# A change to a kernel

A Trainium2 kernel in raw Bass. Each change is traced through the code before it is run; then its result is given, and at the end why.

## The inputs

The reference program's inputs, by name, type and shape:

~~~text
x: float32 [8, 128, 512]
ctx_4096: float32 [8, 128, 512]
fside_Bx32xSxS2_0: float32 [8, 32, 128, 128]
mask_BxSxS2_bk0: bool [8, 128, 128]
L0_attn_up_w: float32 [128, 512]
L0_attn_gate_w: float32 [128, 512]
L0_attn_local_point: float32 [128]
L0_attn_local_approx_output: float32 [512, 128]
L0_attn_fuse_weight: float32 [512, 128, 6]
L0_attn_discount_factor: float32 [6]
L0_attn_ffn_gate_w: float32 [1248, 512]
L0_attn_ffn_up_w: float32 [1248, 512]
L0_attn_ffn_down_w: float32 [512, 1248]
L0_xattn_Wq: float32 [512, 4096]
L0_xattn_Wk: float32 [512, 4096]
L0_xattn_Wv: float32 [512, 4096]
L0_xattn_Wo: float32 [4096, 512]
L0_ffn_W_org: float32 [512, 512]
L0_ffn_lora_down: float32 [8, 512, 64]
L0_ffn_lora_up: float32 [8, 64, 512]
L0_ffn_lora_keys: float32 [8, 128]
L0_ffn_Wq: float32 [128, 512]
L1_attn_qkv_w: float32 [12288, 512]
L1_attn_out_w: float32 [512, 4096]
L1_attn_gate_w: float32 [4096, 512]
L1_attn_norm_w: float32 [4096]
L1_xattn_Wq: float32 [512, 512]
L1_xattn_Wk: float32 [512, 128]
L1_xattn_Wv: float32 [512, 128]
L1_xattn_Wo: float32 [512, 512]
L1_ffn_weight_q3: int8 [8192, 12]
L1_ffn_weight_norm: float32 [8192, 1]
L1_ffn_bias: float32 [512]
~~~

## The kernel

This version passes the check below. Parts that the changes do not touch are left out, as marked.

~~~python
import numpy as np
import concourse.bass as bass
from concourse import mybir
from contextlib import ExitStack
FP32 = mybir.dt.float32
F32R = mybir.dt.float32r
I32 = mybir.dt.int32
U8 = mybir.dt.uint8
ACT = mybir.ActivationFunctionType
ALU = mybir.AluOpType
AX = mybir.AxisListType
P = 128
B, S, D = 8, 128, 512
T = B * S
KC = D // P
HALF = T // 2
HB = B // 2
NSLOT, PIECE = 5, 1024
TAYLOR = 7
FG = 5
FPAD = FG * 256
HG = 16
E, R = 8, 64
KVH, GQ, HD = 8, 4, 16
EPS = 1e-5
MASKED = 1e30
PJ_PER = dict(ln=B, taylor=4, ffn=FG * 8, l0x=HG * 16, l0f=2 * B, l1a=HG * 20, l1xv=4, l1f=4)
# ... lines 28 to 34 stand in the diff
             ("V", 2), ("T", 3), ("F", 3), ("O", 2), ("V", 3), ("F", 4), ("S", 0), ("O", 3), ("F", 5), ("F", 6),
             ("F", 7)]
L1A_STEPS = [("F", 0), ("V", 0), ("F", 1), ("O", 0), ("V", 1), ("F", 2), ("O", 1), ("V", 2), ("F", 3), ("O", 2),
             ("V", 3), ("F", 4), ("O", 3), ("F", 5), ("S", 0), ("F", 6), ("F", 7), ("F", 8), ("F", 9)]
def halves(engine, groups, half, tail=True):
    last = groups - 1
    half((0, 0), None)
    with engine.Fori(0, last) as i:
        half((i, 1), (i, 0))
# ... lines 44 to 47 left out
def starts(order, per):
    at, out = 0, {}
    for name in order:
        out[name] = at
        at += per["ln" if name[:2] == "ln" else name]
    return out
PJ = starts(PJ_ORDER, PJ_PER)
HI = starts(PJ_ORDER, {k: v if k in ("ln", "l1f") else 0 for k, v in PJ_PER.items()})
OU = starts(OU_ORDER, OU_PER)
SC = dict(l0x=0, l1a=HG * B, l1x=2 * HG * B)
# ... lines 58 to 64 stand in the diff
    ffn=[1, 1, 1],
    l0x={3: 1, 4: 1, 0: 1 + FG, 1: 1 + FG},
    l0f={2: 1 + FG, 3: 1 + HG, 4: 1 + HG, 0: 1 + FG + HG, 1: 1 + FG + HG},
    l0f_up=2 + FG,
    l1a={3: 2 + HG, 4: 2 + HG, 0: 2 + FG + HG, 1: 2 + FG + HG, 2: 3 + FG},
    l1x={3: 2 + 2 * HG, 4: 2 + 2 * HG, 0: 2 + FG + 2 * HG, 1: 2 + FG + 2 * HG, 2: 3 + FG + HG},
    l1x_o=3 + 2 * HG,
)
L0X_SLOTS, L0F_SLOTS, L1A_SLOTS = (3, 4, 0, 1), (2, 3, 4, 0, 1), (3, 4, 0, 1, 2)
def build(nc, a):
    ctx = ExitStack()
    with ctx:
# ... lines 77 to 80 left out
        def sem(name):
            return ctx.enter_context(nc.semaphore(name))
        RAW = sb("raw", [P, NSLOT, PIECE])
        WH = sb("w_hi", [P, NSLOT, PIECE], F32R)
        WL = sb("w_lo", [P, NSLOT, PIECE], F32R)
        X = sb("x", [P, B, D])
        XTH = sb("xt_hi", [P, KC, T], F32R)
        XTL = sb("xt_lo", [P, KC, T], F32R)
        with ExitStack() as shared:
            KW = shared.enter_context(nc.sbuf_tensor("keys_whole", [P, 2, T], FP32))
        CH = sb("ctx_hi", [P, KC, T], F32R)
        CL = sb("ctx_lo", [P, KC, T], F32R)
# ... lines 93 to 99 left out
        AH = sb("act_hi", [P, NA], F32R)
# ... lines 101 to 105 left out
        AL = sb("act_lo", [P, NA], F32R)
# ... lines 107 to 117 left out
        PR = sb("probs", [P, 4, 512])
        DT = sb("decay", [P, 256])
        IDN = sb("identity", [P, P])
        BIAS = sb("bias", [P, D])
        Q3 = sb("q3_packed", [P, 4, 16 * 3], I32)
        QN = sb("q3_norm", [P, 4, 16])
# ... lines 124 to 126 left out
        ST = sb("bn_stats", [P, B, 6])
        MV = sb("bn_mean_var", [P, B, 2])
        VE = sb("var_eps", [P, B])
        SD = sb("std", [P, B])
        RS = sb("rstd", [P, B])
        LP = sb("local_point", [P, 1])
        DC = sb("discount", [P, 6])
        CE = sb("coef_exp", [P, 6])
        MX = sb("row_max", [P, 4, 4])
        NM = sb("neg_max", [P, 4, 4])
# ... lines 137 to 140 left out
        KEYS = sb("lora_keys", [P, E])
        with ExitStack() as shared:
            QI = shared.enter_context(nc.sbuf_tensor("q3_int", [P, 4, 64, 3], I32))
        LQ = sb("lora_wq", [P, KC, P])
        SEL = sb("expert_rows", [E, KC, P])
# ... lines 146 to 151 left out
        LCR = sb("lora_coef_rows", [P, KC, B])
        NW = sb("norm_w", [P, 2 * HG])
        ONE = sb("one", [P, 1])
        BM = sb("block_mask", [P, 2])
        SS = sb("mean_sq", [P, B])
        SSD = sb("mean_sq_std", [P, B])
        YR = sb("y_scale", [P, B])
        pj = [psum("pj0"), psum("pj1")]
        sc = [psum("sc0"), psum("sc1")]
# ... lines 161 to 168 stand in the diff
        w_ready = [sem(f"w_ready{s}") for s in range(NSLOT)]
        dve_gate = sem("dve_gate")
        c_in, c_hi, c_ready = [sem("c_in0"), sem("c_in1")], sem("c_hi"), sem("c_ready")
        passed = sem("passed")
        ln_stat, ln_aggr, ln_var, ln_std, ln_rstd, ln_x = (sem(n) for n in
            ("ln_stat", "ln_aggr", "ln_var", "ln_std", "ln_rstd", "ln_x"))
        lt_full, lt_hi, lt_done = sem("lt_full"), sem("lt_hi"), sem("lt_done")
        pj_full, pj_hi, pj_done = sem("pj_full"), sem("pj_hi"), sem("pj_done")
        ou_full, x_done = sem("ou_full"), sem("x_done")
        sc_full, sc_done = sem("sc_full"), sem("sc_done")
        tp_full, tp_done = sem("tp_full"), sem("tp_done")
        pv_full, ct_hi, pv_done = sem("pv_full"), sem("ct_hi"), sem("pv_done")
        ce_ready, ta_d, ta_k, ta_t, ta_hi, ta_lo = (sem(n) for n in
            ("ce_ready", "ta_d", "ta_k", "ta_t", "ta_hi", "ta_lo"))
        ff_sg, ff_hi, ff_lo = (sem(n) for n in ("ff_sg", "ff_hi", "ff_lo"))
        m_ready, fm_ready = sem("m_ready"), [sem("fm_ready0"), sem("fm_ready1")]
        sx_nm, sx_exp, sx_sm, sx_rc, sx_pn = (sem(n) for n in ("sx_nm", "sx_exp", "sx_sm", "sx_rc", "sx_pn"))
        lf_pe, lf_v, lf_a, lf_hi, lf_lo = (sem(n) for n in
            ("lf_pe", "lf_v", "lf_a", "lf_hi", "lf_lo"))
        la_ssq = sem("la_ssq")
        y_zero, la_sg, la_gt, la_sqa, la_gfhi, la_gflo = (
            sem(n) for n in ("y_zero", "la_sg", "la_gt", "la_sqa", "la_gfhi", "la_gflo"))
        la_ss, la_v, la_a, la_y = sem("la_ss"), sem("la_v"), sem("la_a"), sem("la_y")
        pads_zero, pad_ready, on_done = sem("pads_zero"), sem("pad_ready"), sem("on_done")
        kr_full, kr_out, kx_ready, q_full, q_out = (sem(n) for n in ("kr_full", "kr_out", "kx_ready", "q_full", "q_out"))
        gs_full, lx_nm, lx_exp, lx_sum, lx_rc, lx_pn, tn_full, tn_out, pg_full, lx_on = (sem(n) for n in
            ("gs_full", "lx_nm", "lx_exp", "lx_sum", "lx_rc", "lx_pn", "tn_full", "tn_out", "pg_full", "lx_on"))
        dq, w_deq, bias_added = sem("dq"), sem("w_deq"), sem("bias_added")
        def f32(ap):
            return ap.bitcast(FP32)
# ... lines 199 to 221 left out
        SG = PR[:, 0, :]
        def part(t, j):
            return t[:, j // 2, (j % 2) * 256:(j % 2 + 1) * 256]
        def score(j):
            return sc[j // 2][:, (j % 2) * 256:(j % 2 + 1) * 256]
        def turned_probs(j):
            return tp[:, (j % 2) * 256:(j % 2 + 1) * 256]
        def nth(base, i, per, j):
            return i * per + (base + j), (base + j) % 2
        taylor_banks = [[ou[0], ou[1], sc[0], sc[1]], [tp, pv, ou[0], ou[1]]]
        key_banks = [[sc[0], sc[1]], [pv, tp]]
# ... lines 233 to 239 stand in the diff
                if not isinstance(k, int) or k > 0:
                    sp.wait_ge(w_ready[s], k)
                sp.dma_start(RAW[:, s, :], src).then_inc(w_in[s], 16)
            def load_ctx(c):
# ... lines 244 to 255 stand in the diff
                load(s, SLOT["ffn"][s], a["ffn_w"][0, s])
            def load_l0x(i, n):
                s = L0X_SLOTS[n]
                src = a["l0x_w"][i, n] if isinstance(i, int) else a["l0x_w"][bass.ds(i, 1), n].rearrange("a p n -> (a p) n")
                load(s, i + SLOT["l0x"][s], src)
            def load_sides(i):
                for hf in range(2):
                    sp.wait_ge(sx_nm, i * B + (hf + 1) * HB)
                    src = a["side"][i, hf] if isinstance(i, int) else a["side"][bass.ds(i, 1), hf].rearrange("a p n -> (a p) n")
                    sp.dma_start(FS[:, hf].rearrange("p b h s -> p (b h s)"), src).then_inc(fs_in[hf], 16)
            sp.wait_ge(ta_lo, 2 * TAYLOR)
# ... lines 267 to 270 left out
            with sp.Fori(1, FG) as i:
                for s in range(3):
                    load(s, i + SLOT["ffn"][s], a["ffn_w"][bass.ds(i, 1), s].rearrange("a p n -> (a p) n"))
            load_ctx(2)
            load_ctx(3)
            sp.wait_ge(c_ready, KC)
            load(2, SLOT["l0f"][2], a["l0f_w"][0])
            with sp.Fori(0, HG - 1) as i:
# ... lines 279 to 286 left out
            for n in range(1, 5):
                load(L0F_SLOTS[n], SLOT["l0f"][L0F_SLOTS[n]], a["l0f_w"][n])
            load(2, SLOT["l0f_up"], a["l0f_w"][NSLOT])
            with sp.Fori(0, HG) as i:
                for n, s in enumerate(L1A_SLOTS):
                    load(s, i + SLOT["l1a"][s], a["l1a_w"][bass.ds(i, 1), n].rearrange("a p n -> (a p) n"))
                sp.wait_ge(sc_done, i * B + 2 + SC["l1a"])
                sp.dma_start(DT[:], a["decay"][bass.ds(i, 1)].rearrange("a p n -> (a p) n")).then_inc(dt_in, 16)
            for n, s in enumerate((3, 4, 0, 1, 2)):
                load(s, SLOT["l1x"][s], a["l1x_w"][n])
            load(3, SLOT["l1x_o"], a["l1x_w"][NSLOT])
            for b in range(B):
                sp.wait_ge(x_done, OU["l1f"] + b + 1)
                sp.dma_start(a["out"][b], X[:, b, :]).then_inc(out_done, 16)
            sp.wait_ge(out_done, 16 * B)
        @block.gpsimd
        def _(pool):
# ... lines 304 to 307 left out
            def split_lo(s, k):
                pool.wait_ge(w_hi[s], k + 1)
                pool.tensor_tensor(WL[:, s, :], RAW[:, s, :], f32(WH[:, s, :]), ALU.subtract).then_inc(w_ready[s], 1)
            def split(s, k, free=None):
                pool.wait_ge(w_in[s], k * 16 + 16)
                hold(*([free] if free else []))
                pool.tensor_tensor(WH[:, s, :], RAW[:, s, :], ONE[:].broadcast_to((P, PIECE)), ALU.mult).then_inc(w_hi[s], 1)
                pool.wait_ge(w_hi[s], k + 1)
                pool.tensor_tensor(WL[:, s, :], RAW[:, s, :], f32(WH[:, s, :]), ALU.subtract).then_inc(w_ready[s], 1)
            def split_ctx():
                for c in range(KC):
                    src = FSF[:, (c % 2) * T:(c % 2 + 1) * T]
                    pool.wait_ge(c_in[c % 2], 16 * (c // 2 + 1))
                    pool.tensor_tensor(CH[:, c, :], src, ONE[:].broadcast_to((P, T)), ALU.mult).then_inc(c_hi, 1)
# ... lines 322 to 331 stand in the diff
                split(0, i + SLOT["ffn"][0], (pj_full, i * 8 + (PJ["ffn"] - 1)))
                split(1, i + SLOT["ffn"][1], (pj_full, i * 8 + PJ["ffn"]))
                split(2, i + SLOT["ffn"][2], (ou_full, i * B + OU["ffn"]))
            split_ctx()
            def add_masks(i):
                for hf in range(2):
                    pool.wait_ge(fs_in[hf], i * 16 + 16)
                    for h in range(2):
                        pool.tensor_tensor(FS[:, hf, :, h, :], FS[:, hf, :, h, :], M[:, hf * HB:(hf + 1) * HB, :],
                                           ALU.add).then_inc(fm_ready[hf], 1)
            pool.wait_ge(ln_x, 2 * B)
            split(0, SLOT["l0x"][0], (pj_full, PJ["l0x"]))
            pool.wait_ge(m_ready, 1)
            add_masks(0)
            split(1, SLOT["l0x"][1])
            split(2, SLOT["l0f"][2], (ou_full, OU["l0x"]))
            with pool.Fori(1, HG) as i:
                for s in L0X_SLOTS[:3]:
                    split_lo(s, i + SLOT["l0x"][s])
                add_masks(i)
                split_lo(1, i + SLOT["l0x"][1])
# ... lines 353 to 357 left out
            pool.wait_ge(ln_x, 3 * B)
# ... lines 359 to 361 left out
            split(3, SLOT["l1a"][3], (pj_full, PJ["l0f"] + B))
            split(4, SLOT["l1a"][4], (pj_full, PJ["l0f"] + 2 * B))
            split(0, SLOT["l1a"][0])
            pool.wait_ge(ln_x, 4 * B)
            split(1, SLOT["l1a"][1], (ou_full, OU["l0f"] + B))
            split(2, SLOT["l1a"][2])
# ... lines 368 to 371 left out
            def both_heads(hf):
                at = slice(hf * HB, (hf + 1) * HB)
                pool.wait_ge(la_sqa, (HG - 1) * B + (hf + 1) * HB + 2)
                pool.tensor_tensor(SQ[:, at, 0:S], SQ[:, at, 0:S], SQ[:, at, S:2 * S], ALU.add).then_inc(la_ssq, 1)
# ... lines 376 to 381 left out
            def block_keys(n):
# ... lines 383 to 386 left out
                pool.tensor_tensor(KX[:, n % 2, :].rearrange("p (j s) -> p j s", j=2),
                                   KW[:, part, b * S:(b + 1) * S].unsqueeze(1).broadcast_to((P, 2, S)),
                                   BM[:].unsqueeze(2).broadcast_to((P, 2, S)), ALU.mult).then_inc(kx_ready, 1)
            def pad_values(b):
                if b >= 2:
                    pool.wait_ge(pg_full, 2 * (b - 1))
                for part in range(2):
                    v = V1 + b * P + part * 64
                    dst = pads(b)[:, part * P:(part + 1) * P].rearrange("p (k w) -> p k w", w=2 * HD)
                    pool.tensor_tensor(dst[:, :, part * HD:(part + 1) * HD],
                                       AF[:, v:v + 64].rearrange("p (k w) -> p k w", w=HD),
                                       ONE[:].unsqueeze(2).broadcast_to((P, KG, HD)), ALU.mult).then_inc(pad_ready, 1)
            def normalise(n, g):
                pool.wait_ge(lx_rc, n * KG + g + 1)
                p = PR[:, g, :].rearrange("p (h s) -> p h s", h=GQ)
                pool.tensor_tensor(p, p, RC[:, g * GQ:(g + 1) * GQ].unsqueeze(2).broadcast_to((P, GQ, S)),
                                   ALU.mult).then_inc(lx_pn, 1)
# ... lines 404 to 409 left out
            pool.wait_ge(pj_done, PJ["l1xv"] + 4)
# ... lines 411 to 422 left out
        def _(pe):
# ... lines 424 to 428 left out
            def pj_free(n):
                if not isinstance(n, int) or n >= 2:
                    pe.wait_ge(pj_done, n - 1)
# ... lines 432 to 434 left out
            def layer_norm(l):
                turn(l, range(B))
            def turn(l, batches):
                for b in batches:
                    n = PJ[f"ln{l}"] + b
                    pe.wait_ge(ln_x, B * l + b + 1)
                    pj_free(n)
                    for c in range(KC):
                        last = pe.transpose(pj[n % 2][:, c * P:(c + 1) * P], PR[:, b % 2, c * P:(c + 1) * P], IDN[:])
                    last.then_inc(pj_full, 1)
            def turn_rows(l, batches):
                for b in batches:
                    pe.wait_ge(ln_x, B * l + b + 1)
                    if LT[l] + b >= 2:
                        pe.wait_ge(lt_done, LT[l] + b - 1)
                    for c in range(KC):
                        last = pe.transpose(sc[b % 2][:, c * P:(c + 1) * P], PR[:, 2 + b % 2, c * P:(c + 1) * P], IDN[:])
                    last.then_inc(lt_full, 1)
            def project(fill, w, x, width=512):
                n, bank = fill
                pj_free(n)
                for c in range(KC):
                    last = mm3(pj[bank][:, 0:width], w(c), x(c), c == 0, c == KC - 1)
                last.then_inc(pj_full, 1)
            def both(ts, f):
                return tuple(f(t) for t in ts)
            XT, C, W, A = (XTH, XTL), (CH, CL), (WH, WL), (AH, AL)
            def wide(x, hf):
                return lambda c: both(x, lambda t: t[:, c, hf * HALF:(hf + 1) * HALF])
            def rows(x, b):
                return lambda c: both(x, lambda t: t[:, c, b * S:(b + 1) * S])
            def wcols(s, j, cols=256, width=P):
                return lambda c: both(W, lambda t: wslot(t, s, cols)[:, c, j * width:(j + 1) * width])
            def wrows(s):
# ... lines 469 to 480 stand in the diff
                        ready(1 + m // 2, 0)
                    pe.wait_ge(ta_lo, hf * TAYLOR + m + 1)
                    for b in range(HB):
                        if hf and m == 0 and b >= 2:
                            pe.wait_ge(x_done, b - 1)
                        w = both(W, lambda t: t[:, 1 + m // 2, (m % 2) * 512:(m % 2 + 1) * 512])
                        x = both(A, lambda t: grp(t, m)[:, b * S:(b + 1) * S])
                        last = mm3(taylor_banks[hf][b][:], x, w, m == 0, m == TAYLOR - 1)
                        if m == TAYLOR - 1:
                            last.then_inc(ou_full, 1)
                    if m < TAYLOR - 1:
                        last.then_inc(ta_used, 1)
# ... lines 493 to 495 left out
            def ffn_step(now, before, kind, n):
                if kind == "F" and now:
                    i, hf = now
                    s, j = n % 2, n // 2
                    if hf == 0 and j == 0:
                        ready(s, i + SLOT["ffn"][s])
                    project(nth(PJ["ffn"], i, 8, hf * 4 + n), wcols(s, j), wide(XT, hf))
                if kind == "O" and before:
                    i, hf = before
                    m, bank = nth(OU["ffn"], i, B, hf * HB + n)
                    if n == 0:
                        if hf == 0:
                            ready(2, i + SLOT["ffn"][2])
                        pe.wait_ge(ff_lo, i * 4 + (2 * hf + 2))
                    ou_free(m)
                    for j in range(2):
                        last = mm3(ou[bank][:], both(A, lambda t: grp(t, 2 * hf + j)[:, n * S:(n + 1) * S]),
                                   wcols(2, 0, 512, 512)(j), j == 0, j == 1)
                    last.then_inc(ou_full, 1)
# ... lines 515 to 526 left out
            def l0x_step(now, before, kind, n):
                if now if kind in "FS" else before:
# ... lines 529 to 533 left out
                    if kind == "F" and n < 4:
                        s, x = ((3, XT), (4, C))[n // 2]
# ... lines 536 to 546 left out
                    elif kind == "S":
                        pe.wait_ge(pj_done, i * 16 + (PJ["l0x"] + hf * 8 + 4))
# ... lines 549 to 563 left out
                    elif kind == "V":
                        if n == 0:
                            pe.wait_ge(pj_done, i * 16 + (PJ["l0x"] + hf * 8 + 8))
# ... lines 567 to 572 left out
                    else:
# ... lines 574 to 581 left out
                        last.then_inc(ou_full, 1)
# ... lines 583 to 585 left out
            def base(b):
# ... lines 587 to 594 left out
                last.then_inc(pj_full, 1)
# ... lines 596 to 601 left out
            def up(hf, b):
# ... lines 603 to 612 left out
                last.then_inc(ou_full, 1)
# ... lines 614 to 766 left out
            def queries(hf, c):
# ... lines 768 to 775 left out
                if n in (4, 5):
                    pe.wait_ge(x_done, OU["l1x"] + n - 2)
# ... lines 778 to 783 left out
            def scores(n):
# ... lines 785 to 789 left out
                else:
                    pe.wait_ge(pj_done, PJ["ln4"] + B)
                for h in range(2):
                    for g in range(KG):
                        r = slice(32 * g, 32 * g + 32)
                        at = (2 * part + h) * HALF + b % HB * S
# ... lines 796 to 810 left out
            def values(n):
# ... lines 812 to 818 left out
                for g in range(KG):
                    at = part * P + 32 * g
# ... lines 821 to 823 left out
            def output(b):
                pe.wait_ge(on_done, b + 1)
                pe.wait_ge(x_done, OU["l1x"] + b)
# ... lines 827 to 833 left out
                last.then_inc(ou_full, 1)
            def product(b):
                bank = (b + 1) % 2
                pe.wait_ge(pj_done, PJ["ln5"] + b + 1)
                if b:
                    pe.wait_ge(x_done, OU["l1f"] + b - 1)
# ... lines 840 to 843 left out
                last.then_inc(ou_full, 1)
            def turned_weights(c):
# ... lines 846 to 852 left out
                last.then_inc(pj_full, 1)
            pe.wait_ge(pj_done, PJ["ln4"] + HB)
            for s in WQ_SLOTS:
                ready(s, SLOT["l1x"][s])
# ... lines 857 to 887 left out
        def _(act):
            def hi(fill, dst, src, scale=1.0):
                act.wait_ge(pj_full, fill[0] + 1)
                act.activation(dst, src, ACT.Copy, scale=scale).then_inc(pj_hi, 1)
            def layer_norm(l):
                deviation(l)
                turned(l, range(B))
            def deviation(l):
                act.wait_ge(ln_var, LNV[l] + 1)
                act.activation(SD[:], VE[:], ACT.Sqrt).then_inc(ln_std, 1)
            def half_deviation(l, hf):
                at = slice(hf * HB, (hf + 1) * HB)
                act.wait_ge(ln_var, LNV[l] + hf + 1)
                act.activation(SD[:, at], VE[:, at], ACT.Sqrt).then_inc(ln_std, 1)
            def rows_hi(l, batches):
                for b in batches:
                    act.wait_ge(lt_full, LT[l] + b + 1)
                    act.activation(XTH[:, :, b * S:(b + 1) * S], sc[b % 2][:].rearrange("p (c s) -> p c s", c=KC),
                                   ACT.Copy).then_inc(lt_hi, 1)
            def turned(l, batches):
                for b in batches:
                    n, bank = nth(PJ[f"ln{l}"], 0, 0, b)
                    hi((n, bank), XTH[:, :, b * S:(b + 1) * S], pj[bank][:].rearrange("p (c s) -> p c s", c=KC))
            def weight_hi(s, k):
# ... lines 912 to 920 stand in the diff
                        act.wait_ge(*((ta_used, m + 1) if m < TAYLOR - 1 else (ou_full, OU["taylor"] + HB)))
                    act.wait_ge(ta_t, hf * TAYLOR + m + 1)
                    act.activation(grp(AH, m), TY[3 * (m % 2)], ACT.Copy,
                                   scale=CE[:, m - 1:m] if m else 1.0).then_inc(ta_hi, 1)
            def ffn_half(now, before):
                for kind, f in FFN_STEPS:
                    if kind == "F" and now:
                        i, hf = now
                        j = f // 2
                        n, bank = nth(PJ["ffn"], i, 8, hf * 4 + f)
                        if f % 2 == 0:
                            act.wait_ge(pj_full, n + 1)
                            act.wait_ge(pj_done, n)
                            act.activation(SG, pj[bank][:], ACT.Sigmoid).then_inc(ff_sg, 1)
                        else:
                            act.wait_ge(pj_done, n + 1)
                            if j == 0:
                                act.wait_ge(ou_full, i * B + (OU["ffn"] + hf * HB - HB))
                            act.activation(grp(AH, 2 * hf + j), HF[j], ACT.Copy).then_inc(ff_hi, 1)
            halves(act, FG, ffn_half, tail=False)
            half_deviation(1, 0)
            rows_hi(1, range(HB))
            half_deviation(1, 1)
            act.wait_ge(pj_done, PJ["l0x"])
# ... lines 945 to 949 left out
            def l0x_step(now, before, kind, n):
                if now if kind in "FS" else before:
# ... lines 952 to 956 left out
                    def exps(j):
                        act.wait_ge(sx_nm, i * B + (hf * HB + j + 9))
                        for h in range(2):
                            p = part(PR, j)[:, h * S:(h + 1) * S]
                            last = act.activation(p, p, ACT.Exp, bias=NM[:, j, h:h + 1], accum_out=SU[:, j, h:h + 1])
                        last.then_inc(sx_exp, 1)
                    if kind == "F":
                        fill = nth(PJ["l0x"], i, 16, hf * 8 + n)
                        bank = pj[fill[1]]
                        act.wait_ge(pj_full, fill[0] + 1)
                        if n < 4:
                            act.activation(QK[:, n, :], bank[:], ACT.Copy, scale=S ** -0.5 if n < 2 else 1.0).then_inc(pj_done, 1)
                        else:
                            act.activation(VT[:, n - 4, :], bank[:, 0:256], ACT.Copy).then_inc(pj_done, 1)
                        if n in (6, 7):
                            exps(n - 4)
                        if hf and n in (1, 3, 7):
                            slot = {1: 3, 3: 4, 7: 0}[n]
                            weight_hi(slot, i + (SLOT["l0x"][slot] + 1))
                    elif kind == "O":
                        if hf and n == 3:
                            act.wait_ge(ou_full, t + (OU["l0x"] + 1))
                            weight_hi(1, i + (SLOT["l0x"][1] + 1))
# ... lines 980 to 982 left out
                    elif kind == "T":
                        act.wait_ge(tp_full, t + 1)
                        act.activation(TA[:, n % 2, :], turned_probs(n), ACT.Copy).then_inc(tp_done, 1)
                    else:
                        act.wait_ge(pv_full, t + 1)
                        act.wait_ge(ou_full, t + OU["l0x"])
                        act.activation(tile_b(AH), pv[:, 0:256], ACT.Copy).then_inc(ct_hi, 1)
# ... lines 990 to 1010 left out
            act.wait_ge(pj_full, PJ["l0f"] + B)
            weight_hi(2, SLOT["l0f_up"])
            for hf in range(2):
                for e in range(KC):
                    n, bank = nth(PJ["l0f"], 0, 0, B + hf * 4 + e)
                    act.wait_ge(pj_done, n + 1)
                    act.activation(grp(AH, 4 * hf + e), TY[bank], ACT.Copy).then_inc(lf_hi, 1)
# ... lines 1018 to 1026 left out
            def l1a_step(now, before, kind, n):
                if now if kind in "FS" else before:
# ... lines 1029 to 1033 left out
                    if kind == "O":
                        if hf and n == 3:
                            act.wait_ge(ou_full, t + (OU["l1a"] + 1))
                            weight_hi(2, i + (SLOT["l1a"][2] + 1))
                    elif kind == "F":
                        m, bank = nth(PJ["l1a"], i, 20, hf * 10 + n)
                        act.wait_ge(pj_full, m + 1)
                        if n in (4, 5):
                            if not isinstance(i, int) or i or hf:
                                act.wait_ge(la_gt, i * B + hf * HB)
                            act.activation(G[:, n - 4, :], pj[bank][:], ACT.Sigmoid).then_inc(la_sg, 1)
                        else:
                            x = n if n < 4 else n - 2
                            w = 512 if n < 4 else 256
                            act.activation(F[:, x % 2, 0:w], pj[bank][:, 0:w], ACT.Sigmoid).then_inc(la_sg, 1)
# ... lines 1049 to 1051 left out
                    elif kind == "V":
                        bank = n % 2
                        act.wait_ge(la_gt, t + 1)
                        act.wait_ge(ou_full, t + OU["l1a"])
                        act.activation(tile_b(AH), GT[bank], ACT.Copy).then_inc(la_gfhi, 1)
# ... lines 1057 to 1059 left out
            def scale_std(hf):
                act.wait_ge(la_v, 2 * hf + 1)
                at = slice(hf * HB, (hf + 1) * HB)
# ... lines 1063 to 1097 left out
            def exps(n, g):
# ... lines 1099 to 1102 left out
                for h in range(GQ):
                    last = act.activation(PR[:, g, h * S:(h + 1) * S], score_banks[g][:, h * S:(h + 1) * S], ACT.Exp,
                                          bias=NM[:, g, h:h + 1])
# ... lines 1106 to 1161 left out
        def _(dve):
            def lo(fill, hi_at, dst, src, hi_part, scale=None):
                dve.wait_ge(pj_hi, hi_at + 1)
                if scale is None:
                    dve.tensor_tensor(dst, src, f32(hi_part), ALU.subtract).then_inc(pj_done, 1)
                else:
                    dve.scalar_tensor_tensor(dst, src, scale, f32(hi_part), ALU.mult, ALU.subtract).then_inc(pj_done, 1)
            def add_output(n, bank, dst):
                dve.wait_ge(ou_full, n + 1)
# ... lines 1171 to 1173 left out
            def add_last(n, bank, b):
                add_output(n, bank, X[:, b, :])
                dve.wait_ge(x_done, n + 1)
                dve.bn_stats(ST[:, b, :], X[:, b, :]).then_inc(ln_stat, 1)
            def layer_norm(l):
                if l:
                    dve.wait_ge(x_done, OU["l1f"])
                if l == 0:
                    for b in range(B):
                        dve.bn_stats(ST[:, b, :], X[:, b, :]).then_inc(ln_stat, 1)
                deviation(l)
                normed(l)
            def deviation(l):
                dve.wait_ge(ln_stat, B * (l + 1))
# ... lines 1188 to 1190 left out
                dve.wait_ge(ln_aggr, LNV[l] + 1)
                dve.tensor_scalar(VE[:], MV[:, :, 1], EPS, None, ALU.add).then_inc(ln_var, 1)
            def normed(l, between=None):
                dve.wait_ge(ln_std, LNV[l] + 1)
                dve.reciprocal(RS[:], SD[:]).then_inc(ln_rstd, 1)
                dve.wait_ge(ln_rstd, LNV[l] + 1)
                def turned(b):
                    n, bank = nth(PJ[f"ln{l}"], 0, 0, b)
                    at = (slice(None), slice(None), slice(b * S, (b + 1) * S))
                    lo((n, bank), HI[f"ln{l}"] + b, XTL[at], pj[bank][:].rearrange("p (c s) -> p c s", c=KC), XTH[at])
                for b in range(B):
                    if b >= 2:
                        dve.wait_ge(pj_full, PJ[f"ln{l}"] + b - 1)
                    dve.tensor_scalar(PR[:, b % 2, :], X[:, b, :], MV[:, b, 0:1], RS[:, b:b + 1],
                                      ALU.subtract, ALU.mult).then_inc(ln_x, 1)
# ... lines 1206 to 1211 left out
            def half_deviation(l, hf):
                dve.wait_ge(ln_stat, B * l + (hf + 1) * HB)
                for b in range(hf * HB, (hf + 1) * HB):
                    last = dve.bn_aggr(MV[:, b, :], ST[:, b, :])
                last.then_inc(ln_aggr, 1)
                dve.wait_ge(ln_aggr, LNV[l] + hf + 1)
                at = slice(hf * HB, (hf + 1) * HB)
                dve.tensor_scalar(VE[:, at], MV[:, at, 1], EPS, None, ALU.add).then_inc(ln_var, 1)
            def half_rstd(l, hf):
                at = slice(hf * HB, (hf + 1) * HB)
                dve.wait_ge(ln_std, LNV[l] + hf + 1)
                dve.reciprocal(RS[:, at], SD[:, at]).then_inc(ln_rstd, 1)
                dve.wait_ge(ln_rstd, LNV[l] + hf + 1)
            def row(l, b):
                if b >= 2:
                    dve.wait_ge(lt_full, LT[l] + b - 1)
                dve.tensor_scalar(PR[:, 2 + b % 2, :], X[:, b, :], MV[:, b, 0:1], RS[:, b:b + 1],
                                  ALU.subtract, ALU.mult).then_inc(ln_x, 1)
            def row_lo(l, b):
                at = (slice(None), slice(None), slice(b * S, (b + 1) * S))
                turned = sc[b % 2][:].rearrange("p (c s) -> p c s", c=KC)
                dve.wait_ge(lt_hi, LT[l] + b + 1)
                last = dve.tensor_tensor(XTL[at], turned, f32(XTH[at]), ALU.subtract)
                if l == 2:
                    last = dve.tensor_reduce(XM[:, :, b], turned, axis=AX.X, op=ALU.add)
# ... lines 1237 to 1241 left out
            def widen():
                dve.tensor_copy(QI[:], Q3[:].bitcast(U8).rearrange("p o (n k) -> p o n k", k=3)).then_inc(dq, 1)
                norm = QN[:].rearrange("p o g -> p (o g)")
# ... lines 1245 to 1259 left out
            def dequantise(part):
                n = part * 512
                at = slice(n, n + 512)
                g = slice(n // 32, n // 32 + 16)
                norm = QN[:].rearrange("p o g -> p (o g)")
                wg = W3[:, at].rearrange("p (g n) -> p g n", n=32)
                if part == 0:
                    dve.wait_ge(dq, FIELD_END[8])
                dve.tensor_scalar(W3[:, at], W8[:, at], 1.0 / 7.0, None, ALU.mult).then_inc(w_deq, 1)
                dve.wait_ge(w_deq, 3 * part + 1)
                dve.tensor_tensor(wg, wg, QN2[:, g].unsqueeze(2).broadcast_to((P, 16, 32)), ALU.mult).then_inc(w_deq, 1)
                dve.wait_ge(w_deq, 3 * part + 2)
                dve.tensor_tensor(wg, wg, norm[:, g].unsqueeze(2).broadcast_to((P, 16, 32)), ALU.subtract).then_inc(w_deq, 1)
            dve.sem_inc(sc_done, 2)
            dve.sem_inc(tp_done, 2)
# ... lines 1275 to 1283 stand in the diff
                    xb = X[:, hf * HB + b, :]
# ... lines 1285 to 1294 stand in the diff
                dve.tensor_scalar(delta, pj[1 - bank0][:], LP[:], None, ALU.subtract).then_inc(ta_d, 1)
                dve.wait_ge(ta_d, hf + 1)
# ... lines 1297 to 1302 stand in the diff
                    if m + 1 < TAYLOR:
                        src, dst = TY[3 * (m % 2)], TY[3 * ((m + 1) % 2)]
                        dve.wait_ge(ta_t, hf * TAYLOR + m + 1)
                        if hf * TAYLOR + m:
                            dve.wait_ge(ta_lo, hf * TAYLOR + m)
                        if m + 1 == 5:
                            dve.tensor_tensor(dst, src, delta, ALU.mult).then_inc(ta_k, 1)
                            dve.wait_ge(ta_k, hf + 1)
                            dve.tensor_tensor(dst, dst, keep, ALU.mult).then_inc(ta_t, 1)
                        else:
                            dve.tensor_tensor(dst, src, delta, ALU.mult).then_inc(ta_t, 1)
                    dve.wait_ge(ta_hi, hf * TAYLOR + m + 1)
                    if m:
                        dve.scalar_tensor_tensor(grp(AL, m), TY[3 * (m % 2)], CE[:, m - 1:m], f32(grp(AH, m)),
                                                 ALU.mult, ALU.subtract).then_inc(ta_lo, 1)
                    else:
                        dve.tensor_tensor(grp(AL, m), TY[0], f32(grp(AH, m)), ALU.subtract).then_inc(ta_lo, 1)
                if hf:
                    taylor_outputs(1)
            def ffn_half(now, before):
                def chunk_lo(i, hf, j):
                    dve.wait_ge(ff_hi, i * 4 + (2 * hf + j + 1))
                    g = 2 * hf + j
                    dve.tensor_tensor(grp(AL, g), HF[j], f32(grp(AH, g)), ALU.subtract).then_inc(ff_lo, 1)
                for kind, f in FFN_STEPS:
                    if kind == "F" and now:
                        i, hf = now
                        j = f // 2
                        n, bank = nth(PJ["ffn"], i, 8, hf * 4 + f)
                        if f % 2 == 0:
                            dve.wait_ge(ff_sg, i * 4 + (2 * hf + j + 1))
                            dve.wait_ge(pj_done, n)
                            dve.tensor_tensor(HF[j], pj[bank][:], SG, ALU.mult).then_inc(pj_done, 1)
                            if j:
                                chunk_lo(i, hf, 0)
                        else:
                            dve.wait_ge(pj_full, n + 1)
                            dve.wait_ge(pj_done, n)
                            dve.tensor_tensor(HF[j], HF[j], pj[bank][:], ALU.mult).then_inc(pj_done, 1)
# ... lines 1342 to 1347 left out
            def ffn_output(i, hf, f):
                m, bank = nth(OU["ffn"], i, B, hf * HB + f)
                (add_last if isinstance(i, int) and i == FG - 1 else add_output_b)(m, bank, hf * HB + f)
            halves(dve, FG, ffn_half, tail=False)
            half_deviation(1, 0)
            ffn_output(FG - 1, 1, 0)
            half_rstd(1, 0)
# ... lines 1355 to 1369 left out
            dve.wait_ge(mask_in, 16)
            dve.tensor_scalar(MF, MI[:].bitcast(U8).rearrange("p b s -> p (b s)"), -1.0, MASKED,
                              ALU.add, ALU.mult).then_inc(m_ready, 1)
# ... lines 1373 to 1381 left out
            def l0x_step(now, before, kind, n):
                def biased_max(i, hf, j):
# ... lines 1384 to 1394 left out
                    dve.tensor_scalar(NM[:, j, 0:2], MX[:, j, 0:2], -1.0, MASKED / 10,
                                      ALU.mult, ALU.min).then_inc(sx_nm, 1)
                def normalise(i, hf, j):
# ... lines 1398 to 1404 left out
                    dve.tensor_tensor(p, p, RC[:, 0:2].unsqueeze(2).broadcast_to((P, 2, S)), ALU.mult).then_inc(sx_pn, 1)
                if now if kind in "FS" else before:
# ... lines 1407 to 1421 left out
                    elif kind == "V":
                        dve.wait_ge(ct_hi, t + 1)
                        dve.tensor_tensor(tile_b(AL), pv[:, 0:256], f32(tile_b(AH)), ALU.subtract).then_inc(pv_done, 1)
# ... lines 1425 to 1430 left out
            def add_base(b):
                n, bank = nth(PJ["l0f"], 0, 0, b)
                dve.wait_ge(pj_full, n + 1)
                dve.wait_ge(pj_done, n)
                dve.tensor_tensor(X[:, b, :], X[:, b, :], pj[bank][:], ALU.add).then_inc(pj_done, 1)
# ... lines 1436 to 1583 left out
            def mean_square(hf):
                at = slice(hf * HB, (hf + 1) * HB)
                dve.wait_ge(la_ss, hf + 1)
                dve.tensor_scalar(SS[:, at], tp[:, at], 1.0 / (2 * HG * P), EPS, ALU.mult, ALU.add).then_inc(la_v, 1)
            def scaled(hf):
                at = slice(hf * HB, (hf + 1) * HB)
# ... lines 1590 to 1613 left out
            def turn_lo(l, b):
                n, bank = nth(PJ[f"ln{l}"], 0, 0, b)
                at = (slice(None), slice(None), slice(b * S, (b + 1) * S))
# ... lines 1617 to 1652 left out
            def row_sums(n, g):
                t = n * KG + g
                at = slice(g * GQ, (g + 1) * GQ)
# ... lines 1656 to 1660 left out
            def heads(b):
                dve.wait_ge(lx_on, b + 1)
                at = slice(ON1, ON1 + 512)
# ... lines 1664 to 1745 left out
def kernel(**inputs):
# ... lines 1747 to 1764 left out
    ffn = np.stack([in_cols(fp[0]), in_cols(fp[1]), out_rows(fp[2])], 1)
    X0 = "L0_xattn_"
    l0x = np.stack([in_cols(g[X0 + n].T) for n in ("Wq", "Wk", "Wv")] + [out_rows(g[X0 + "Wo"])], 1)
# ... lines 1768 to 1789 left out
    arrays = dict(
        x=g["x"], ctx_t=g["ctx_4096"].reshape(T, KC, P).transpose(1, 2, 0), side=side,
        mask=g["mask_BxSxS2_bk0"].view(np.int32).transpose(1, 0, 2),
        taylor_w=tw, ffn_w=ffn, l0x_w=l0x, l0f_w=l0f, l1a_w=l1a, l1x_w=l1x,
        identity=np.eye(P, dtype=np.float32), local_point=g[L0 + "local_point"].reshape(P, 1),
        discount=np.broadcast_to(g[L0 + "discount_factor"], (P, 6)),
        bias=np.broadcast_to(g["L1_ffn_bias"], (P, D)), lora_keys=g[F0 + "lora_keys"].T,
        lora_wq=blocks(g[F0 + "Wq"].T), expert_rows=experts.reshape(E, KC, P),
        norm_w=g[L1 + "norm_w"].reshape(2 * HG, P).T, one=np.ones((P, 1), np.float32),
# ... lines 1799 to 1811 left out
~~~

## The check

Each version is built for the chip and then run in the instruction-level simulator with its race detector on. The run must end, and the outputs must be finite and agree with the reference within bounds. A version can fail by a data race, a semaphore race, a deadlock, NaN or inf, wrong values, a read of memory that it has not written, or a refusal by the build. The simulator fills memory that was never written with NaN and refuses most reads of bytes that still belong to an earlier tile. The race detector takes semaphore waits and drains, with what follows from them, as order. Queue order serves between TensorE's matmuls and transposes, except in the row-tile case below; on another engine it does not order a compute instruction's write after an earlier compute instruction's read, whatever the distance. It also counts as data races, when nothing orders them, two engines on one PSUM bank and 32-partition quadrant, reads included; two matmuls from different row tiles of one tiling mode into one bank and quadrant; and two Pool instructions in which different Q7 cores both read or both write the same 16 partitions, the cores being counted from each operand's start partition. A wait on an engine's compute instruction covers its earlier compute instructions. Most reads of SBUF or PSUM bytes last written under another tensor's name are refused, padding included.

## Change 1, to the kernel above

~~~diff
--- before.py
+++ after.py
@@ -28,7 +28,7 @@
 PJ_ORDER = ["ln0", "taylor", "ffn", "l0x", "l0f", "l1a", "l1xv", "ln4", "l1f", "ln5"]
 OU_PER = dict(taylor=B, ffn=FG * B, l0x=HG * B, l0f=B, l1a=HG * B, l1x=B, l1f=B)
 OU_ORDER = ["taylor", "ffn", "l0x", "l0f", "l1a", "l1x", "l1f"]
-CONSTS_IN = ["identity", "local_point", "discount", "bias", "lora_keys", "lora_wq", "expert_rows", "norm_w",
+CONSTS_IN = ["local_point", "discount", "bias", "lora_keys", "lora_wq", "expert_rows", "norm_w",
              "one", "block_mask", "q3", "q3_norm"]
 FFN_STEPS = [("F", 0), ("F", 1), ("O", 0), ("F", 2), ("O", 1), ("F", 3), ("O", 2), ("O", 3)]
 L0X_STEPS = [("T", 0), ("F", 0), ("V", 0), ("T", 1), ("F", 1), ("O", 0), ("V", 1), ("T", 2), ("F", 2), ("O", 1),
@@ -58,7 +58,8 @@
 PV = dict(l0x=0, l1a=HG * B)
 KG = 4
 NG = B * KVH // KG
-LNV = [0, 1, 3, 5, 7, 9]
+LNV = [0, 2, 4, 6, 8, 10]
+LN0_FILL, TAYLOR_FILL = [0, 1, 2, 3, 6, 7, 8, 9], [4, 5, 10, 11]
 LT = [None, 0, B, 2 * B]
 SLOT = dict(
     taylor=[0] * 5,
@@ -161,8 +162,8 @@
         tp = psum("tp")
         pv = psum("pv")
         ou = [psum("ou0"), psum("ou1")]
-        consts_in, x_in, fs_in, mask_in = sem("consts_in"), sem("x_in"), [sem("fs_in0"), sem("fs_in1")], sem("mask_in")
-        dt_in, out_done = sem("dt_in"), sem("out_done")
+        consts_in, x_in, fs_in, mask_in = sem("consts_in"), [sem("x_in0"), sem("x_in1")], [sem("fs_in0"), sem("fs_in1")], sem("mask_in")
+        dt_in, out_done, identity_in = sem("dt_in"), sem("out_done"), sem("identity_in")
         w_in = [sem(f"w_in{s}") for s in range(NSLOT)]
         ta_used = sem("ta_used")
         w_hi = [sem(f"w_hi{s}") for s in range(NSLOT)]
@@ -233,7 +234,7 @@
         score_banks, turn_banks = [sc[0], sc[1], pj[0], pj[1]], [tp, ou[1]]
         query_banks = [ou[0], ou[1], pv, ou[0]]
         block = ctx.enter_context(nc.Block())
-        CONSTS = [IDN[:], LP[:], DC[:], BIAS[:], KEYS[:], LQ[:], SEL[:], NW[:], ONE[:], BM[:], Q3[:], QN[:]]
+        CONSTS = [LP[:], DC[:], BIAS[:], KEYS[:], LQ[:], SEL[:], NW[:], ONE[:], BM[:], Q3[:], QN[:]]
         @block.sync
         def _(sp):
             def load(s, k, src):
@@ -244,12 +245,16 @@
                 if c >= 2:
                     sp.wait_ge(c_ready, c - 1)
                 sp.dma_start(FSF[:, (c % 2) * T:(c % 2 + 1) * T], a["ctx_t"][c]).then_inc(c_in[c % 2], 16)
-            for n in range(2):
+            def load_x(n):
                 sp.dma_start(X[:, n * HB:(n + 1) * HB, :],
-                             a["x"][n * HB:(n + 1) * HB].rearrange("b p d -> p b d")).then_inc(x_in, 16)
+                             a["x"][n * HB:(n + 1) * HB].rearrange("b p d -> p b d")).then_inc(x_in[n], 16)
+            sp.dma_start(IDN[:], a["identity"]).then_inc(identity_in, 16)
+            load_x(0)
+            load(0, 0, a["taylor_w"][0])
+            load_x(1)
             for dst, name in zip(CONSTS, CONSTS_IN):
                 sp.dma_start(dst, a[name]).then_inc(consts_in, 16)
-            for s in range(NSLOT):
+            for s in range(1, NSLOT):
                 load(s, 0, a["taylor_w"][s])
             sp.dma_start(MI[:], a["mask"]).then_inc(mask_in, 16)
             for s in range(3):
@@ -322,10 +327,12 @@
                     pool.wait_ge(c_hi, c + 1)
                     pool.tensor_tensor(CL[:, c, :], src, f32(CH[:, c, :]), ALU.subtract).then_inc(c_ready, 1)
             pool.wait_ge(consts_in, 16 * len(CONSTS))
-            for s in range(NSLOT):
+            pool.wait_ge(ln_x, B)
+            for s in range(1, NSLOT):
                 split(s, 0)
-            for s in range(3):
-                split(s, SLOT["ffn"][s], (ou_full, OU["taylor"] + B) if s else (pj_full, PJ["taylor"] + 4))
+            split(0, SLOT["ffn"][0], (pj_full, PJ["taylor"] + 4))
+            for s in range(1, 3):
+                split(s, SLOT["ffn"][s], (ta_used, TAYLOR - 1 + 2 * s))
             for s in L0X_SLOTS[:2]:
                 split(s, SLOT["l0x"][s])
             with pool.Fori(1, FG) as i:
@@ -469,12 +476,22 @@
                 return lambda c: both(W, lambda t: wpair(t, s, c, 512))
             def ready(s, k):
                 pe.wait_ge(w_ready[s], k + 1)
+            def fill0(k):
+                return PJ["ln0"] + k, k % 2
+            pe.wait_ge(identity_in, 16)
+            for hf in range(2):
+                for b in range(hf * HB, (hf + 1) * HB):
+                    n, bank = fill0(LN0_FILL[b])
+                    pe.wait_ge(ln_x, b + 1)
+                    pj_free(n)
+                    for c in range(KC):
+                        last = pe.transpose(pj[bank][:, c * P:(c + 1) * P], PR[:, b % 4, c * P:(c + 1) * P], IDN[:])
+                    last.then_inc(pj_full, 1)
+                if hf == 0:
+                    ready(0, 0)
+                for j in range(2):
+                    project(fill0(TAYLOR_FILL[2 * hf + j]), wcols(0, j), wide(XT, hf))
             pe.wait_ge(consts_in, 16 * len(CONSTS))
-            layer_norm(0)
-            ready(0, 0)
-            for hf in range(2):
-                for j in range(2):
-                    project(nth(PJ["taylor"], 0, 0, 2 * hf + j), wcols(0, j), wide(XT, hf))
             for hf in range(2):
                 for m in range(TAYLOR):
                     if hf == 0 and m % 2 == 0:
@@ -912,9 +929,18 @@
                 act.wait_ge(w_in[s], k * 16 + 16)
                 act.wait_ge(w_hi[s], k)
                 act.activation(WH[:, s, :], RAW[:, s, :], ACT.Copy).then_inc(w_hi[s], 1)
+            def rows0_hi(hf):
+                for b in range(hf * HB, (hf + 1) * HB):
+                    n = PJ["ln0"] + LN0_FILL[b]
+                    hi((n, n % 2), XTH[:, :, b * S:(b + 1) * S], pj[n % 2][:].rearrange("p (c s) -> p c s", c=KC))
+            half_deviation(0, 0)
+            act.wait_ge(w_in[0], 16)
+            act.activation(WH[:, 0, :], RAW[:, 0, :], ACT.Copy).then_inc(w_hi[0], 1)
+            rows0_hi(0)
+            half_deviation(0, 1)
             act.wait_ge(consts_in, 16 * len(CONSTS))
             act.activation(CE[:], DC[:], ACT.Exp, scale=-1.0).then_inc(ce_ready, 1)
-            layer_norm(0)
+            rows0_hi(1)
             for hf in range(2):
                 for m in range(TAYLOR):
                     if hf:
@@ -1275,9 +1301,32 @@
             dve.sem_inc(pv_done, 1)
             dve.sem_inc(sx_nm, B)
             dve.sem_inc(la_sqa, 2)
-            dve.wait_ge(x_in, 32)
-            dve.wait_ge(ce_ready, 1)
-            layer_norm(0)
+            def rows0_stats(hf):
+                dve.wait_ge(x_in[hf], 16)
+                for b in range(hf * HB, (hf + 1) * HB):
+                    dve.bn_stats(ST[:, b, :], X[:, b, :]).then_inc(ln_stat, 1)
+                half_deviation(0, hf)
+            def row0(b):
+                dve.tensor_scalar(PR[:, b % 4, :], X[:, b, :], MV[:, b, 0:1], RS[:, b:b + 1],
+                                  ALU.subtract, ALU.mult).then_inc(ln_x, 1)
+            def row0_lo(b):
+                n = PJ["ln0"] + LN0_FILL[b]
+                at = (slice(None), slice(None), slice(b * S, (b + 1) * S))
+                lo((n, n % 2), HI["ln0"] + b, XTL[at], pj[n % 2][:].rearrange("p (c s) -> p c s", c=KC), XTH[at])
+            rows0_stats(0)
+            half_rstd(0, 0)
+            for b in range(HB):
+                row0(b)
+                if b:
+                    row0_lo(b - 1)
+            row0_lo(HB - 1)
+            dve.wait_ge(w_hi[0], 1)
+            dve.tensor_tensor(WL[:, 0, :], RAW[:, 0, :], f32(WH[:, 0, :]), ALU.subtract).then_inc(w_ready[0], 1)
+            rows0_stats(1)
+            half_rstd(0, 1)
+            for b in range(HB, B):
+                dve.wait_ge(pj_full, PJ["ln0"] + LN0_FILL[b - HB] + 1)
+                row0(b)
             def taylor_outputs(hf):
                 for b in range(HB):
                     dve.wait_ge(ou_full, OU["taylor"] + hf * HB + b + 1)
@@ -1285,10 +1334,13 @@
                     dve.tensor_tensor(xb, xb, taylor_banks[hf][b][:], ALU.add).then_inc(x_done, 1)
             for hf in range(2):
                 up, delta, keep = TY[0], TY[1], TY[2]
-                n0, bank0 = nth(PJ["taylor"], 0, 0, 2 * hf)
+                n0 = PJ["ln0"] + TAYLOR_FILL[2 * hf]
+                bank0 = n0 % 2
                 dve.wait_ge(pj_full, n0 + 1)
                 if hf:
                     dve.wait_ge(ta_lo, TAYLOR)
+                else:
+                    dve.wait_ge(consts_in, 16 * len(CONSTS))
                 dve.tensor_copy(up, pj[bank0][:]).then_inc(ta_t, 1)
                 dve.wait_ge(pj_full, n0 + 2)
                 dve.wait_ge(ta_t, hf * TAYLOR + 1)
@@ -1297,6 +1349,10 @@
                 dve.tensor_scalar(keep, delta, -2.5, None, ALU.is_ge).then_inc(pj_done, 1)
                 dve.wait_ge(pj_done, n0 + 1)
                 dve.scalar_tensor_tensor(keep, delta, 2.5, keep, ALU.is_le, ALU.mult).then_inc(pj_done, 1)
+                if hf == 0:
+                    for b in range(HB, B):
+                        row0_lo(b)
+                    dve.wait_ge(ce_ready, 1)
                 if hf:
                     taylor_outputs(0)
                 for m in range(TAYLOR):
~~~

### Trace

1. Hunks in order.
 - CONSTS_IN / CONSTS: identity leaves the constant list (12 DMAs become 11).
 - LNV becomes [0,2,4,6,8,10]. New LN0_FILL = [0,1,2,3,6,7,8,9] and TAYLOR_FILL = [4,5,10,11].
 - Semaphores: x_in becomes two, identity_in is added.
 - SP: identity, x half 0, taylor slot 0, x half 1, constants, slots 1 to 4.
 - Pool: waits ln_x 8, splits slots 1 to 4 only; the ffn splits of slots 1 and 2 are held by ta_used.
 - PE: LN0 transposes (PR slots b%4, pj banks) interleaved with taylor projections.
 - ACT: half deviations, WH slot 0, XTH in halves.
 - DVE: half statistics, PR rows, XTL, WL slot 0; taylor bank and fill numbers; XTL for batches 4 to 7 moved after the first `keep`.

2. LNV. Layer 0 now runs `half_deviation(0, hf)` twice, giving ln_aggr, ln_var and ln_std two counts each. Layer 1 then starts at 2. The old spacing after layer 0 was 2 per layer, and the new table keeps it. This closes for the printed functions.

3. Loads. Half 0 of X is waited with `dve.wait_ge(x_in[hf], 16)`, one DMA per semaphore, so no other DMA can fill the count. IDN is read by PE after `pe.wait_ge(identity_in, 16)`. The constants are still waited in full, 16*11, by PE, Pool and ACT, and by DVE through the added `else` before LP is used. ONE is read by Pool after its consts_in wait.

4. Slot 0 weights. ACT waits w_in[0] >= 16, writes WH[:,0] and makes w_hi[0] = 1. DVE waits `w_hi[0], 1`, writes WL[:,0] and makes w_ready[0] = 1. SP's `load(0, 1, ...)` waits w_ready[0] >= 1; DVE's own read of RAW is finished by then, and ACT's read precedes it through w_hi. Pool's `split(0, 1, (pj_full, 12))` writes WH[:,0] after all twelve fills, so after the last taylor projection. ACT's increment of w_hi[0] precedes Pool's through w_ready, PE and pj_full. No semaphore race here.

5. Pool's ffn holds. ta_used rises 6 per half (m = 0..5). Slot 1 serves m = 0,1 and slot 2 serves m = 2,3. In half 1, m = 1 makes the count 8 and m = 3 makes it 10. `TAYLOR - 1 + 2 * s` gives 8 for s=1 and 10 for s=2, exactly the last reads. The body of `hold` is left out, but its argument keeps its form.

6. Deadlock by Pool's `wait_ge(ln_x, B)`? Rows 4 to 7 on DVE need x_in[1], ln_std 2 from ACT, and pj_full up to LN0_FILL[3]+1 = 4. PE gets fills 0 to 3 from ln_x 1 to 4 and pj_done. For fill 2 pj_free wants pj_done >= 1, which row0_lo(0) gives after row0(1). For fill 3 it wants 2, which row0_lo(1) gives. Nothing there needs Pool. ACT's half_deviation(0,1) follows rows0_hi(0), which needs only fills 0 to 3. No cycle.

7. PR slots. row0(b) for b = 4..7 overwrites slot b%4 after `pj_full >= LN0_FILL[b - HB] + 1`, that is 1, 2, 3, 4: the transpose that read the slot is complete. PE fill for b=4 waits ln_x >= 5. This closes.

8. Count of pj_done by hand. row0_lo(0..3) makes 1..4. In taylor half 0, n0 = 4 and bank0 = 0; the `keep` tensor_scalar makes 5, `wait_ge(pj_done, n0 + 1)` = 5 passes, and the second keep makes 6. Then row0_lo(4..7) makes 7, 8, 9, 10. Half 1 has n0 = 10 and makes 11 and 12. The total through taylor is 12, as the later PJ starts require. pj_hi, from HI["ln0"]+b+1, is 1..8 in batch order, matching ACT.

9. Does PE's projection of half 0 see all of XTH and XTL for batches 0 to 3? `project(fill0(4), ..., wide(XT, 0))` waits pj_done >= 3 only, while row0_lo(3) is the fourth increment. But `ready(0, 0)` precedes it: w_ready[0] >= 1 comes from a DVE instruction issued after row0_lo(3), and a wait on an engine's compute instruction covers its earlier compute instructions. ACT's XTH of batch 3 precedes row0_lo(3) through pj_hi 4. Closed by `ready(0, 0)`.

10. Same question for half 1. PE issues transposes for b = 4..7 as fills 6, 7, 8, 9, whose pj_free waits are pj_done >= 5, 6, 7, 8. Then `if hf == 0: ready(0, 0)` is skipped, and `project(fill0(10), wcols(0, 0), wide(XT, 1))` runs. Its only printed wait is pj_free(10): `pe.wait_ge(pj_done, n - 1)` = 9. By step 8, count 9 is row0_lo(6). `wide(XT, 1)` reads columns HALF..T of XTH and XTL, that is batches 4 to 7. XTL of batch 7 is written by row0_lo(7), whose increment is count 10. XTH of batch 7 is written by ACT with pj_hi count 8, which only row0_lo(7) waits for.

11. Can any other wait order them? PE passed ln_x >= 8 before fill 9, but that covers DVE only up to row0(7), ahead of row0_lo(4..7). The consts_in wait comes after both projections. ready(0,0) covers DVE only up to the WL write. pj_free(11) wants 10 and would cover row0_lo(7), but it follows fill 10's matmuls. mm3's body is left out; its arguments name operands and flags and no semaphore.
 In the old order fills 8 and 9 read half 0 and stood between the last LN fill (7) and the first half-1 projection (fill 10, pj_done >= 9, all eight rows done). Now fill 10 directly follows fill 9, whose completion is count 10. The margin of one fill is gone.

12. How it shows. When count 9 arrives, DVE goes on to row0_lo(7) while PE begins fill 10 reading the same XTL columns; ACT's write of XTH for batch 7 is also unordered with that read. The missing order does not depend on timing. The two accesses are unordered in every schedule.

13. Remaining places. Fill banks: `pj[1 - bank0]` with bank0 = 0 gives bank 1 for fills 5 and 11, which agrees. Fill 6 (bank 0) waits pj_done >= 5, given by the first keep; that keep follows the copy of bank 0 (ta_t wait) and the delta read of bank 1. Fill 7 waits 6. No PSUM bank conflict there. The DVE and ACT operands added are SBUF or PSUM fp32 reads with SBUF results, in forms used elsewhere in the kernel.

14. Weighing: slot 0's weights, ta_used, LNV and the PR slots close. The one fault is fill 10 reading batch 7 of XTH and XTL with pj_done >= 9 instead of 10. The forecast is a data race between PE's read and the DVE and ACT writes.

Verdict before the run: it fails with a data race (chance of passing: 4 in 100).

### Result

The version failed with a data race.

~~~text
RaceCondition: Single-core race (core 0)
READ(xt_hi) without proper synchronization with prior op WRITE(xt_hi) which is Activation instruction #12, but this READ is only synchronized with Activation instructions through #11.
Prior Instruction I-4841 : ACT Activation wait:S[pj_full]>=10 out=[dt.float32r@xt_hi_set+896:[[4096, 128], [1024, 4], [1, 128]]] in=[dt.float32@pj1_set:[[512, 128], [1, 512]], 0, 1, 0] func=ActivationFunctionType.Copy  update:S[pj_hi]++1
Current Instruction I-798 :  PE Matmult wait:S[pj_done]>=9 out=[dt.float32@pj0_set:[[512, 128], [1, 512]]] in=[dt.float32r@xt_hi_set+512:[[4096, 128], [1, 512]], dt.float32r@w_hi_set:[[5120, 128], [1, 128]]] start_tensor_calc=True stop_tensor_calc=False tile_size=(128, 128) tile_position=(0, 0) 
~~~

## Trying a fix

Step 10 found this: I-798 is fill 10 at `pj_done` 9; I-4841 writes batch 7 (`xt_hi` +896, `pj_full` 10). It needs count 10. Likewise, replacing Pool's `ou_full` hold with `ta_used` 10 left the slot 3 and 4 `l0x` splits unordered after half 1's m = 4 to 6.

~~~diff
--- before.py
+++ after.py
@@ -335,5 +335,5 @@
                 split(s, SLOT["ffn"][s], (ta_used, TAYLOR - 1 + 2 * s))
             for s in L0X_SLOTS[:2]:
-                split(s, SLOT["l0x"][s])
+                split(s, SLOT["l0x"][s], (ou_full, OU["taylor"] + B))
             with pool.Fori(1, FG) as i:
                 split(0, i + SLOT["ffn"][0], (pj_full, i * 8 + (PJ["ffn"] - 1)))
@@ -490,4 +490,6 @@
                 if hf == 0:
                     ready(0, 0)
+                else:
+                    pe.wait_ge(pj_done, PJ["ln0"] + TAYLOR_FILL[2])
                 for j in range(2):
                     project(fill0(TAYLOR_FILL[2 * hf + j]), wcols(0, j), wide(XT, hf))
~~~

Count 10 is `row0_lo(7)`, which follows ACT's last half-1 write through `pj_hi` 8 and needs only fill 9, so the wait closes the race without a cycle. `ou_full` 8 follows every taylor matmul and needs no later Pool work, so slots 3 and 4 are safe to overwrite. The main remaining risk is a left-out alias of `TY`, or a left-out line that relied on the old Pool order. Chance of passing: 85 in 100.

The patched version passed the check.

The run confirms that the race is gone; the patched version was not run on a chip. The wait for count 10 cures it and keeps the new fill order. The hold on slots 3 and 4 was not tested alone, and the cause states it flatly although `hold` and some SP lines are left out. Slot 3 is held longer than its reads need: `ta_used` 12 would do, so some overlap with m = 6 is given up.

## Why change 1 failed

A wait that frees a bank covers only the increments up to its own count, with what is ordered before them. By itself it orders a read of the data only where every producer's write is, or is ordered before, an instruction that makes one of those increments. In the kernel before the change, fills 8 and 9 read half 0 and stood between the last transpose and the first half-1 projection, so the bank wait covered all eight rows.

The rule is the check's: a read on one engine and a write of the same bytes on another need an order through semaphore waits or drains. The Trainium skill's overview says engines run in parallel and synchronise only through semaphores, so a chip could also multiply stale or half-written columns.

The trace in hindsight. Steps 10 and 11 decided it, and their counts hold. Step 14's "The one fault is fill 10" is likely false. `split(s, SLOT["l0x"][s])` for slots 3 and 4 carried no hold, and followed only `ta_used` 10. In half 1, slot 3 is read for m = 4 and 5 (last count 12) and slot 4 for m = 6. The old hold at `OU["taylor"] + B` covered both. Step 5 checked slots 1 and 2 only. The patched version holds both slots at `OU["taylor"] + B`. No run showed this second race, and the body of `hold` and some SP load lines are left out. Step 11 took `mm3` from its arguments, its body being left out; the message bears it out.

To carry over. When fills on a shared counter are reordered, recount for each consumer whether its bank-free wait, or another wait such as `ready(0, 0)` in half 0, still covers every producer of the data it reads. When a hold is relaxed, check the later unheld writes that it used to cover.
